# A change to a kernel

A Trainium2 kernel in Tile for eight cores. Each change is traced through the code before it is run; then its result is given, and at the end why.

## The inputs

From the reference program:

~~~python
kernel_name = 'mk_xattn_ffn_d1_seqx_r2_6088c4'
~~~

The reference program's inputs, by name, type and shape, before any split over the cores:

~~~text
x: bfloat16 [2, 2048, 512]
ctx_1024: bfloat16 [2, 128, 512]
mask_Bx1xSxS2_fk0: bfloat16 [2, 1, 2048, 128]
L0_xattn_wq_w: bfloat16 [512, 512]
L0_xattn_wq_b: bfloat16 [512]
L0_xattn_wk_w: bfloat16 [512, 512]
L0_xattn_wk_b: bfloat16 [512]
L0_xattn_wv_w: bfloat16 [512, 512]
L0_xattn_wv_b: bfloat16 [512]
L0_xattn_wo_w: bfloat16 [512, 512]
L0_xattn_wo_b: bfloat16 [512]
L0_ffn_w_freq_real: bfloat16 [512, 512]
L0_ffn_w_freq_imag: bfloat16 [512, 512]
L0_ffn_bias: bfloat16 [512]
~~~

## The kernel

This version passes the check below.

~~~python
import numpy as np
import concourse.bass as bass
import concourse.tile as tile
from concourse import mybir
from concourse.kernels.custom_comms.operand import get_peer_info
from concourse.libnrt import PhysicalAddress, logical_to_physical_core_id
from concourse.masks import make_identity
BF = mybir.dt.bfloat16
F32 = mybir.dt.float32
ACT = mybir.ActivationFunctionType
ALU = mybir.AluOpType
ENG = mybir.EngineType
D = 512
H = 16
HD = 32
ROWS = 512
KEYS = 128
N_CORES = 8
TINY = 1e-36
WARM = 8
LOAD = dict(
    x0=2800, x1=2800, wq=4400, cs=4800, x2=5600, x3=5600, bqk=5650, wk=7200, ms=7950, wv=9550,
    wr=11150, ft=11750, wi=13350, bo=13750, gt=15350, wo=16950, bf=17350,
)
EPS = 1e-5
def input_shard_spec():
    rows = ("core_b", "hbm")
    return {
        "x": ("core_a", rows, None),
        "ctx_1024": ("core_a", None, None),
        "mask_Bx1xSxS2_fk0": ("core_a", None, rows, None),
    }
def _bf16(a):
    import jax.numpy as jnp
    return np.asarray(jnp.asarray(a.astype(np.float32)).astype(jnp.bfloat16))
def _tables():
    k = np.arange(D)
    ang = 2.0 * np.pi * ((k[:, None] * k[None, :]) % D) / D
    C, S = np.cos(ang), np.sin(ang)
    f = np.zeros((4, 128, 2, 2, 192))
    g = np.zeros((2, 128, 4, 512))
    for nb in range(4):
        for par in range(2):
            n = slice(nb * 128 + par, nb * 128 + 128, 2)
            t = np.concatenate([S[:256, n], C[:256, n], -S[:256, n]], axis=1)
            f[nb, :, :, par] = t.reshape(2, 128, 192).transpose(1, 0, 2)
    for jh in range(2):
        j = slice(jh * 256, jh * 256 + 256)
        t = np.concatenate([C[:, j], -S[:, j]], axis=1) / D
        g[jh] = t.reshape(4, 128, 512).transpose(1, 0, 2)
    return _bf16(f), _bf16(g)
ORDER = [
    "ct", "st0", "st1", "rs0", "xh0", "rs1", "xt0", "xh1", "st2", "xe0:ACT", "xt1", "pb", "rs2",
    "pbe:ACT", "q0", "cte:DVE", "st3", "xh2", "xe1:ACT", "q0e:ACT", "k", "mt", "ke:DVE", "rs3",
    "xt2", "xh3", "mte:ACT", "s1", "s0", "e1", "q1", "xe2:DVE", "nz1", "e0", "xt3", "nz0",
    "q1e:ACT", "fr1", "pc1:Pool", "xe3:ACT", "fi0", "v", "ve:ACT", "s3", "pc0:Pool", "q3", "fr0",
    "pa0:Pool", "pa1:Pool", "e3", "nz3", "pb1:Pool", "s2", "fi1", "q3e:ACT", "e2", "q2", "pv1",
    "nz2", "pa3:Pool", "q2e:ACT", "pc3:DVE", "s5", "pb3:Pool", "u00", "xb1", "s4", "u10", "e5",
    "rc1", "pc2:DVE", "pv3", "pb2:Pool", "nz5", "rc3", "u01", "pb0:Pool", "nt1", "s7", "pa2:Pool",
    "e4", "nt3", "ue0:ACT", "pc5:Pool", "nz4", "pv2", "pb5:Pool", "e7", "rc2", "pc4:Pool", "pv0",
    "u11", "pa5:DVE", "rc0", "nt2", "ue1:ACT", "pa4:Pool", "nz7", "nt0", "s6", "a1", "e6", "pv5",
    "pb4:Pool", "m", "rc5", "pv4", "pb7:Pool", "nz6", "rc4", "ae1:ACT", "pc7:Pool", "me:ACT", "b1",
    "nt5", "nt4", "pa7:DVE", "a2", "pv7", "xb2", "ae2:ACT", "x11", "ga", "xb0", "rc7", "a0", "b2",
    "pa6:DVE", "xf1:DVE", "pb6:DVE", "nt7", "pc6:DVE", "ag", "ae0:ACT", "b0", "x12", "pv6", "x10",
    "xf0:Pool", "rc6", "nt6", "c2", "ce2:ACT", "c0", "a3", "ce0:ACT", "ae3:DVE", "c1", "mo2", "mo0",
    "xb3", "ce1:DVE", "b3", "nm0", "d0", "nm2", "mo1", "sq0", "x13", "l20", "c3", "r20", "xf2:Pool",
    "sq2", "xf3:Pool", "l22", "y0", "nm1", "d2", "sq1", "ce3:DVE", "mo3", "l21", "d1", "r22", "nm3",
    "y2", "sq3", "r21", "d3", "y1", "z0", "l23", "z1", "o0", "z2", "r23", "y3", "z3", "o3", "o1",
    "o2",
]
class Plan:
    def __init__(self):
        self.t = {}
    def add(self, name, eng, dur, deps=(), emit=None, at=0, take=None, give=(), alt=None):
        assert name not in self.t, name
        self.t[name] = dict(
            name=name, eng=eng, dur=dur, deps=list(deps), emit=emit, at=at, take=take,
            give=list(give), alt=alt,
        )
    def order(self):
        assert {e.split(":")[0] for e in ORDER} == set(self.t)
        return ORDER
def kernel(tc, ins, outs):
    nc = tc.nc
    x = ins["x"][:, :, :][0].rearrange("(t p) d -> p t d", p=128)
    ctx = ins["ctx_1024"][:, :, :][0]
    mask = ins["mask_Bx1xSxS2_fk0"][:, :, :, :][0, 0].rearrange("(t p) k -> p t k", p=128)
    out = outs[0][:, :, :].rearrange("b s d -> (b s) d")
    ftab_np, gtab_np = _tables()
    ftab = nc.inline_tensor(ftab_np, name="ftab")
    gtab = nc.inline_tensor(gtab_np, name="gtab")
    def wview(name):
        return ins[name][:, :].rearrange("(kb p) d -> p kb d", p=128)
    with (
        tc.tile_pool(name="const", bufs=1) as cp,
        tc.tile_pool(name="work", bufs=2) as wp,
        tc.tile_pool(name="small", bufs=4) as sp,
        tc.tile_pool(name="psc", bufs=2, space=bass.MemoryType.PSUM) as psc,
        tc.tile_pool(name="pctx", bufs=2, space=bass.MemoryType.PSUM) as pctx,
        tc.tile_pool(name="pgen", bufs=2, space=bass.MemoryType.PSUM) as pgen,
        tc.manual_schedule(
            engines={ENG.PE, ENG.Activation, ENG.DVE, ENG.Pool, ENG.SP}
        ),
    ):
        xs = cp.tile([128, 4, D], BF, name="xs")
        cs = cp.tile([128, D], BF, name="cs")
        bqk = cp.tile([8, 128], BF, name="bqk")
        wk = cp.tile([128, 4, D], BF, name="wk")
        wq = cp.tile([128, 4, D], BF, name="wq")
        ms = cp.tile([128, 4, KEYS], BF, name="ms")
        wv = cp.tile([128, 4, D], BF, name="wv")
        bv = cp.tile([1, D], BF, name="bv")
        wr = cp.tile([128, 4, D], BF, name="wr")
        wi = cp.tile([128, 4, D], BF, name="wi")
        bo = cp.tile([128, D], BF, name="bo")
        bf = cp.tile([128, D], BF, name="bf")
        ft = cp.tile([128, 2, 2, 192], BF, name="ft")
        gt = cp.tile([128, 4, 512], BF, name="gt")
        wo = cp.tile([128, 4, D], BF, name="wo")
        nc.sync.dma_start(xs[:, 0:2], x[:, 0:2])
        nc.scalar.dma_start(wq[:], wview("L0_xattn_wq_w"))
        nc.scalar.preload_act_table_set("natural_log_exp_and_others")
        nc.sync.dma_start(cs[:], ctx[:, :])
        nc.sync.dma_start(xs[:, 2:4], x[:, 2:4])
        nc.sync.dma_start(bqk[0:4, :], ins["L0_xattn_wq_b"][:].rearrange("(a b) -> a b", b=128))
        nc.sync.dma_start(bqk[4:8, :], ins["L0_xattn_wk_b"][:].rearrange("(a b) -> a b", b=128))
        nc.sync.dma_start(wk[:], wview("L0_xattn_wk_w"))
        nc.sync.dma_start(ms[:], mask)
        nc.sync.dma_start(bv[:], ins["L0_xattn_wv_b"][:].rearrange("(a b) -> a b", a=1))
        nc.sync.dma_start(wv[:], wview("L0_xattn_wv_w"))
        def load_freq(t, name):
            w = wview(name)
            nc.gpsimd.memset(t[0:1, 0], 0.0)
            nc.sync.dma_start(t[1:128, 0], w[1:128, 0])
            nc.sync.dma_start(t[:, 1:4], w[:, 1:4])
        load_freq(wr, "L0_ffn_w_freq_real")
        pid = nc.sync.partition_id()
        nc.sync.dma_start(
            ft[:], ftab[:, :, :, :, :][bass.ds(pid // 2, 1)].rearrange("a p k r n -> (a p) k r n")
        )
        load_freq(wi, "L0_ffn_w_freq_imag")
        nc.sync.dma_start(bo[:], ins["L0_xattn_wo_b"][:].partition_broadcast(128))
        nc.sync.dma_start(
            gt[:], gtab[:, :, :, :][bass.ds(pid % 2, 1)].rearrange("a p k n -> (a p) k n")
        )
        nc.sync.dma_start(wo[:], wview("L0_xattn_wo_w"))
        nc.sync.dma_start(bf[:], ins["L0_ffn_bias"][:].partition_broadcast(128))
        tiny = cp.tile([128, 128], BF, name="tiny")
        nc.vector.memset(tiny[:], TINY)
        epst = cp.tile([128, 1], F32, name="epst")
        nc.vector.memset(epst[:], EPS)
        mean_w = cp.tile([128, 1], BF, name="mean_w")
        nc.vector.memset(mean_w[:], -1.0 / D)
        one = cp.tile([1, 128], BF, name="one")
        nc.vector.memset(one[:], 1.0)
        va = cp.tile([128, H, HD + 1], BF, name="va")
        nc.vector.memset(va[:], 1.0)
        ident = cp.tile([128, 128], BF, name="ident")
        make_identity(nc, ident[:])
        def keep_warm(n):
            w = psc.tile([128, 512], F32, name="warm", tag="sps")
            for _ in range(n):
                nc.tensor.matmul(
                    w[:], tiny[:], va[:].rearrange("p h d -> p (h d)")[:, 0:512],
                    start=True, stop=True,
                )
        def transposes(src, pool=pgen, tag="gen"):
            pt = pool.tile([128, len(src), 128], BF, name="pt", tag=tag)
            for i, s in enumerate(src):
                nc.tensor.transpose(pt[:, i], s, ident[:])
            return pt
        def blocks(ap):
            return [ap[:, i * 128 : (i + 1) * 128] for i in range(4)]
        def phys(logical):
            return PhysicalAddress.from_phys(logical_to_physical_core_id(logical))
        def engines(src, dst):
            return bin(get_peer_info(src, dst).peer_dma_mask).count("1")
        def sb(name, shape, dtype=BF):
            return cp.tile(shape, dtype, name=name)
        bT = sb("bT", [128, 8], F32)
        cT = sb("cT", [128, 4, KEYS])
        xh = sb("xh", [128, 4, D])
        xT = sb("xT", [128, 4, ROWS])
        qT = sb("qT", [128, 4, ROWS])
        kT = sb("kT", [128, 4, KEYS])
        mT = sb("mT", [128, 4, 128])
        xb = sb("xb", [128, 4, D], F32)
        ctl = sb("ctl", [128, 4, D])
        x1 = sb("x1", [128, 4, D])
        x1b = sb("x1b", [128, 4, D], F32)
        ys = sb("ys", [128, 4, D])
        sdr = sb("sdr", [128, 2, 2, D])
        sdi = sb("sdi", [128, 2, 2, D])
        uT = sb("uT", [128, 4, 256])
        msl = sb("msl", [128, 256])
        mall = sb("mall", [128, N_CORES, 256])
        rx = sb("rx", [128, 4, N_CORES - 1, D])
        P = Plan()
        ps, tl = {}, {}
        def small(name):
            tl[name] = sp.tile([128, 1], F32, name=name, tag=name.rstrip("0123456789"))
            return tl[name]
        def copy_out(dst, src):
            def emit(eng):
                if eng == "ACT":
                    nc.scalar.copy(dst(), src())
                else:
                    nc.vector.tensor_copy(dst(), src())
            return emit
        def evac(name, src, dst, dep=None, act=478, dve=331, view=lambda ap: ap, first="ACT"):
            d = {"ACT": act, "DVE": dve}
            P.add(
                name, first, d[first], [dep or src],
                copy_out(dst, lambda: view(ps[src][:])), give=[src], alt=d,
            )
        def transpose_piece(name, src, pool=pgen, tag="gen"):
            def emit():
                ps[name] = transposes(src(), pool, tag)
            return emit
        P.add("ct", "PE", 430, emit=transpose_piece("ct", lambda: blocks(cs)), at=LOAD["cs"], take="gen")
        evac("cte", "ct", lambda: cT[:])
        def emit():
            ps["pb"] = pctx.tile([128, 8], BF, name="pb", tag="cps")
            nc.tensor.transpose(ps["pb"][:], bqk[:], ident[0:8, 0:8])
        P.add("pb", "PE", 60, emit=emit, at=LOAD["bqk"], take="cps")
        evac("pbe", "pb", lambda: bT[:], act=58, dve=70)
        def emit():
            ps["k"] = pgen.tile([128, 4, KEYS], F32, name="kps", tag="gen")
            for d in range(4):
                for k in range(4):
                    nc.tensor.matmul(
                        ps["k"][:, d], wk[:, k, d * 128 : (d + 1) * 128], cT[:, k],
                        start=(k == 0), stop=(k == 3),
                    )
        P.add("k", "PE", 986, ["cte"], emit, at=LOAD["wk"], take="gen")
        def add_bias(dst, src, b0, n, width):
            nc.vector.tensor_tensor(
                dst, src, bT[:, b0 : b0 + n].unsqueeze(2).broadcast_to([128, n, width]), ALU.add
            )
        def bias_evac(name, src, dst, b0, n, width, first):
            def emit(eng):
                if eng == "DVE":
                    add_bias(dst, ps[src][:], b0, n, width)
                else:
                    for i in range(n):
                        nc.scalar.activation(
                            dst[:, i], ps[src][:, i], ACT.Identity, bias=bT[:, b0 + i : b0 + i + 1]
                        )
            d = {"DVE": 602, "ACT": n * (144 + int(width * 0.833))}
            P.add(name, first, d[first], [src, "pbe"], emit, give=[src], alt=d)
        bias_evac("ke", "k", kT[:], 4, 4, KEYS, "DVE")
        def emit():
            ps["v"] = pgen.tile([128, D], F32, name="vps", tag="gen")
            for k in range(4):
                nc.tensor.matmul(ps["v"][:], cT[:, k], wv[:, k], start=(k == 0), stop=False)
            nc.tensor.matmul(ps["v"][:], one[:], bv[:], start=False, stop=True)
        P.add("v", "PE", 1310, ["cte"], emit, at=LOAD["wv"], take="gen")
        evac(
            "ve", "v", lambda: va[:, :, 0:HD], dve=602,
            view=lambda ap: ap.rearrange("p (h d) -> p h d", h=H),
        )
        P.add(
            "mt", "PE", 264, emit=transpose_piece("mt", lambda: [ms[:, t] for t in range(4)], pctx, "cps"),
            at=LOAD["ms"], take="cps",
        )
        evac("mte", "mt", lambda: mT[:])
        for t in range(4):
            def emit(t=t):
                st = sp.tile([128, 6], F32, name="st", tag="st")
                nc.vector.bn_stats(st[:], xs[:, t])
                tl["mv", t] = sp.tile([128, 2], F32, name="mv", tag="mv")
                nc.vector.bn_aggr(tl["mv", t][:], st[:])
            P.add(f"st{t}", "DVE", 810, emit=emit, at=LOAD[f"x{t}"])
            def emit(t=t):
                nc.scalar.activation(small(f"lnx{t}")[:], tl["mv", t][:, 1:2], ACT.Ln, bias=epst[:])
                nc.scalar.activation(small(f"rsx{t}")[:], tl[f"lnx{t}"][:], ACT.Exp, scale=-0.5)
            P.add(f"rs{t}", "ACT", 430, [f"st{t}"], emit)
            def emit(t=t):
                nc.vector.tensor_scalar(
                    xh[:, t], xs[:, t], tl["mv", t][:, 0:1], tl[f"rsx{t}"][:], ALU.subtract, ALU.mult
                )
            P.add(f"xh{t}", "DVE", 323, [f"rs{t}"], emit)
            P.add(
                f"xt{t}", "PE", 264, [f"xh{t}"],
                transpose_piece(f"xt{t}", lambda t=t: blocks(xh[:, t]), pctx, "cps"), take="cps",
            )
            evac(f"xe{t}", f"xt{t}", lambda t=t: xT[:, :, t * 128 : (t + 1) * 128])
        def q_piece(name, r0, n, blks):
            def emit():
                ps[name] = pgen.tile([128, len(blks), n], F32, name="qps", tag="gen")
                for i, db in enumerate(blks):
                    for k in range(4):
                        nc.tensor.matmul(
                            ps[name][:, i], wq[:, k, db * 128 : (db + 1) * 128], xT[:, k, r0 : r0 + n],
                            start=(k == 0), stop=(k == 3),
                        )
            P.add(
                name, "PE", 1050, [f"xe{t}" for t in range(r0 // 128, (r0 + n) // 128)], emit,
                at=LOAD["wq"], take="gen",
            )
        q_piece("q0", 0, 128, range(4))
        bias_evac("q0e", "q0", qT[:, :, 0:128], 0, 4, 128, "DVE")
        q_piece("q1", 128, 128, range(4))
        bias_evac("q1e", "q1", qT[:, :, 128:256], 0, 4, 128, "DVE")
        q_piece("q2", 256, 256, range(0, 2))
        bias_evac("q2e", "q2", qT[:, 0:2, 256:512], 0, 2, 256, "ACT")
        q_piece("q3", 256, 256, range(2, 4))
        bias_evac("q3e", "q3", qT[:, 2:4, 256:512], 2, 2, 256, "ACT")
        for t in range(4):
            P.add(
                f"xb{t}", "Pool", 1105, [], at=LOAD["bo"],
                emit=lambda t=t: nc.gpsimd.tensor_tensor(xb[:, t], xs[:, t], bo[:], ALU.add),
            )
        for nm, w, sd in (("r", wr, sdr), ("i", wi, sdi)):
            for par, op in enumerate((ALU.add, ALU.subtract)):
                P.add(
                    f"f{nm}{par}", "DVE", 602, [], at=LOAD["w" + nm],
                    emit=lambda w=w, sd=sd, par=par, op=op: nc.vector.tensor_tensor(
                        sd[:, par], w[:, 0:2], w[:, 2:4], op
                    ),
                )
        for op in range(2):
            for o in range(2):
                def emit(op=op, o=o):
                    if o == 0:
                        ps[f"u{op}0"] = pgen.tile([128, 2, 2, 64, 2], F32, name="ups", tag="gen")
                    c = op * 2 + o
                    ob = slice(c * 128, (c + 1) * 128)
                    for par in range(2):
                        dst = ps[f"u{op}0"][:, o, :, :, par]
                        for k in range(2):
                            nc.tensor.matmul(
                                dst, sdr[:, par, k, ob], ft[:, k, par, 64:192],
                                start=(k == 0), stop=False,
                            )
                        for k in range(2):
                            nc.tensor.matmul(
                                dst, sdi[:, par, k, ob], ft[:, k, par, 0:128],
                                start=False, stop=(k == 1),
                            )
                deps = ["fr0", "fr1", "fi0", "fi1"] if o == 0 else [f"u{op}0"]
                P.add(
                    f"u{op}{o}", "PE", 470, deps, emit, at=LOAD["ft"], take="gen" if o == 0 else None
                )
            evac(
                f"ue{op}", f"u{op}0", lambda op=op: uT[:, op * 2 : op * 2 + 2], dep=f"u{op}1", dve=602,
                view=lambda ap: ap.rearrange("p o c n r -> p o (c n r)"),
            )
        def emit():
            ps["m"] = pgen.tile([128, 256], F32, name="mps", tag="gen")
            for o in range(4):
                nc.tensor.matmul(ps["m"][:], uT[:, o, 0:128], gt[:, o, 0:256], start=(o == 0), stop=False)
                nc.tensor.matmul(ps["m"][:], uT[:, o, 128:256], gt[:, o, 256:512], start=False, stop=(o == 3))
        P.add("m", "PE", 1048, ["ue0", "ue1"], emit, at=LOAD["gt"], take="gen")
        evac("me", "m", lambda: msl[:], act=264, dve=335)
        cc_of = []
        def emit():
            cc = cc_of[0]
            for arm in tc.SwitchCoreId([ENG.Pool], n=128):
                rank = arm.logical % N_CORES
                base = arm.logical - rank
                nrecv = 0
                for off in range(1, N_CORES):
                    to = phys(base + (rank + off) % N_CORES)
                    peer = get_peer_info(arm.pa, to)
                    cc.remote_dma(
                        mall[:, rank], msl[:], remote_sem=cc.sems[0],
                        pid=peer.peer_pid, routing_id=peer.peer_routing_id,
                        dma_engine_mask=peer.peer_dma_mask, local_sem=cc.sems[5],
                    )
                    nrecv += engines(to, arm.pa)
                nc.gpsimd.tensor_copy(mall[:, rank], msl[:])
                cc.wait_inc(cc.sems[0], nrecv, acquire=[mall[:]])
        P.add("ga", "Pool", 1000, ["me"], emit)
        P.add("ag", "AG", 3500, ["ga"])
        for i in range(8):
            t, gp = divmod(i, 2)
            def emit(i=i, t=t, gp=gp):
                ps[f"s{i}"] = psc.tile([128, 2, 4, 128], F32, name="sps", tag="sps")
                for blk in range(4):
                    for g in range(2):
                        pr = slice((gp * 2 + g) * 32, (gp * 2 + g) * 32 + 32)
                        nc.tensor.matmul(
                            ps[f"s{i}"][:, g, blk], kT[pr, blk], qT[pr, blk, t * 128 : (t + 1) * 128],
                            start=True, stop=True,
                        )
            q = {0: ["q0e"], 1: ["q1e"], 2: ["q2e", "q3e"], 3: ["q2e", "q3e"]}[t]
            P.add(f"s{i}", "PE", 373, ["ke"] + q, emit, take="sps")
            def emit(i=i):
                tl[f"e{i}"] = wp.tile([128, 8, 128], BF, name="e", tag="e", bufs=8)
                nc.scalar.activation(
                    tl[f"e{i}"][:], ps[f"s{i}"][:].rearrange("p g b r -> p (g b) r"),
                    ACT.Exp, scale=float(HD) ** -0.5,
                )
            P.add(f"e{i}", "ACT", 904, [f"s{i}"], emit)
            def emit(i=i, t=t):
                tl[f"nz{i}"] = wp.tile([128, 8, 128], BF, name="nz", tag="nz", bufs=8)
                nc.vector.scalar_tensor_tensor(
                    tl[f"nz{i}"][:], ps[f"s{i}"][:].rearrange("p g b r -> p (g b) r"), 0.0,
                    mT[:, t].unsqueeze(1).broadcast_to([128, 8, 128]),
                    ALU.not_equal, ALU.mult,
                )
                tl[f"p{i}"] = wp.tile([128, 8, 128], BF, name="p", tag="p", bufs=8)
            P.add(f"nz{i}", "DVE", 1135, [f"e{i}", "mte"], emit, give=[f"s{i}"])
            for nm, a, b, first in (("pa", 0, 2, "DVE"), ("pb", 2, 4, "Pool"), ("pc", 4, 8, "Pool")):
                def emit(eng, i=i, a=a, b=b):
                    e = nc.vector if eng == "DVE" else nc.gpsimd
                    e.tensor_tensor(
                        tl[f"p{i}"][:, a:b], tl[f"e{i}"][:, a:b], tl[f"nz{i}"][:, a:b], ALU.mult
                    )
                d = {"DVE": 67 + (b - a) * 67, "Pool": 60 + (b - a) * 262}
                P.add(f"{nm}{i}", first, d[first], [f"nz{i}"], emit, alt=d)
            def emit(i=i, gp=gp):
                cps = ps[f"pv{i}"] = pctx.tile([128, 4, 2, HD + 1], F32, name="cps", tag="cps")
                vg = va[:].rearrange("p (b r) d -> p b r d", r=4)[:, :, gp * 2 : gp * 2 + 2]
                nc.tensor.matmul(cps[:], tiny[:], vg, start=True, stop=False, skip_group_check=True)
                for g in range(2):
                    for blk in range(4):
                        nc.tensor.matmul(
                            cps[:, blk, g], tl[f"p{i}"][:, g * 4 + blk], vg[:, blk, g],
                            start=False, stop=(g == 1 and blk == 3), skip_group_check=True,
                        )
            P.add(f"pv{i}", "PE", 436, [f"pa{i}", f"pb{i}", f"pc{i}", "ve"], emit, take="cps")
            def emit(i=i):
                tl[f"rc{i}"] = sp.tile([128, 4, 2], F32, name="rc", tag="rc")
                nc.vector.reciprocal(tl[f"rc{i}"][:], ps[f"pv{i}"][:, :, :, HD])
            P.add(f"rc{i}", "DVE", 115, [f"pv{i}"], emit)
            def emit(i=i, t=t, gp=gp):
                nc.vector.tensor_tensor(
                    ctl[:, t].rearrange("p (b r d) -> p b r d", b=4, r=4)[:, :, gp * 2 : gp * 2 + 2],
                    ps[f"pv{i}"][:, :, :, 0:HD],
                    tl[f"rc{i}"][:].unsqueeze(3).broadcast_to([128, 4, 2, HD]),
                    ALU.mult,
                )
            P.add(f"nt{i}", "DVE", 335, [f"rc{i}"], emit, give=[f"pv{i}"])
        def send(t):
            cc = cc_of[0]
            for arm in tc.SwitchCoreId([ENG.Pool, ENG.SP], n=128):
                rank = arm.logical % N_CORES
                base = arm.logical - rank
                root = phys(base)
                if t == 0:
                    nsent = sum(
                        engines(arm.pa, phys(base + (rank + off) % N_CORES))
                        for off in range(1, N_CORES)
                    )
                    cc.wait_inc(
                        cc.sems[5], nsent, acquire_for_writing=[msl[:]], block_collective=True
                    )
                if rank:
                    peer = get_peer_info(arm.pa, root)
                    cc.remote_dma(
                        rx[:, t, rank - 1], ys[:, t], remote_sem=cc.sems[1 + t],
                        pid=peer.peer_pid, routing_id=peer.peer_routing_id,
                        dma_engine_mask=peer.peer_dma_mask,
                    )
                else:
                    total = sum(engines(phys(base + r_), root) for r_ in range(1, N_CORES))
                    cc.wait_inc(cc.sems[1 + t], total, acquire=[rx[:, t]])
                    ov = out.rearrange("(c t p) d -> t p c d", t=4, p=128)
                    nc.sync.dma_start(ov[t][:, 0], ys[:, t])
                    nc.sync.dma_start(ov[t][:, 1:8], rx[:, t])
        for t in range(4):
            P.add(
                f"a{t}", "PE", 264, [f"nt{2 * t}", f"nt{2 * t + 1}"],
                transpose_piece(f"a{t}", lambda t=t: blocks(ctl[:, t])), take="gen",
            )
            tl[f"ae{t}"] = cp.tile([128, 4, 128], BF, name=f"cTt{t}")
            evac(f"ae{t}", f"a{t}", lambda t=t: tl[f"ae{t}"][:])
            def emit(t=t):
                ps[f"b{t}"] = pgen.tile([128, D], F32, name="ops", tag="gen")
                for k in range(4):
                    nc.tensor.matmul(
                        ps[f"b{t}"][:], tl[f"ae{t}"][:, k], wo[:, k], start=(k == 0), stop=(k == 3)
                    )
            P.add(f"b{t}", "PE", 1052, [f"ae{t}"], emit, at=LOAD["wo"], take="gen")
            P.add(
                f"x1{t}", "DVE", 602, [f"b{t}", f"xb{t}"],
                lambda t=t: nc.vector.tensor_tensor(x1[:, t], ps[f"b{t}"][:], xb[:, t], ALU.add),
                give=[f"b{t}"],
            )
            P.add(
                f"xf{t}", "Pool", 1105, [f"x1{t}"],
                lambda eng, t=t: (nc.vector if eng == "DVE" else nc.gpsimd).tensor_tensor(
                    x1b[:, t], x1[:, t], bf[:], ALU.add
                ),
                at=LOAD["bf"], alt={"Pool": 1105, "DVE": 602},
            )
            P.add(
                f"c{t}", "PE", 264, [f"x1{t}"],
                transpose_piece(f"c{t}", lambda t=t: blocks(x1[:, t])), take="gen",
            )
            tl[f"ce{t}"] = cp.tile([128, 4, 128], BF, name=f"x1T{t}")
            evac(f"ce{t}", f"c{t}", lambda t=t: tl[f"ce{t}"][:])
            def emit(t=t):
                ps[f"mo{t}"] = pctx.tile([128, 1], F32, name="nmean_ps", tag="cps")
                for k in range(4):
                    nc.tensor.matmul(
                        ps[f"mo{t}"][:], tl[f"ce{t}"][:, k], mean_w[:], start=(k == 0), stop=(k == 3)
                    )
            P.add(f"mo{t}", "PE", 76, [f"ce{t}"], emit, take="cps")
            P.add(
                f"nm{t}", "ACT", 52, [f"mo{t}"],
                lambda t=t: nc.scalar.copy(small(f"nmean{t}")[:], ps[f"mo{t}"][:]), give=[f"mo{t}"],
            )
            def emit(t=t):
                junk = wp.tile([128, D], BF, name="junk")
                nc.scalar.activation(
                    junk[:], x1[:, t], ACT.Square, bias=tl[f"nmean{t}"][:],
                    accum_out=small(f"ssd{t}")[:],
                )
            P.add(f"sq{t}", "ACT", 740, [f"nm{t}"], emit)
            P.add(
                f"l2{t}", "ACT", 188, [f"sq{t}"],
                lambda t=t: nc.scalar.activation(
                    small(f"lny{t}")[:], tl[f"ssd{t}"][:], ACT.Ln, bias=epst[:], scale=1.0 / D
                ),
            )
            P.add(
                f"r2{t}", "ACT", 95, [f"l2{t}"],
                lambda t=t: nc.scalar.activation(
                    small(f"rsy{t}")[:], tl[f"lny{t}"][:], ACT.Exp, scale=-0.5
                ),
            )
            def emit(t=t):
                ps[f"d{t}"] = pgen.tile([128, D], F32, name="yps", tag="gen")
                for k in range(4):
                    nc.tensor.matmul(
                        ps[f"d{t}"][:], tl[f"ce{t}"][:, k],
                        mall[:, 2 * k : 2 * k + 2].rearrange("p a f -> p (a f)"),
                        start=(k == 0), stop=(k == 3),
                    )
            P.add(f"d{t}", "PE", 1052, [f"ce{t}", "ag"], emit, take="gen")
            P.add(
                f"y{t}", "DVE", 663, [f"d{t}", f"r2{t}", f"xf{t}"],
                lambda t=t: nc.vector.scalar_tensor_tensor(
                    ys[:, t], ps[f"d{t}"][:], tl[f"rsy{t}"][:], x1b[:, t], ALU.mult, ALU.add
                ),
                give=[f"d{t}"],
            )
            P.add(
                f"z{t}", "Pool", 350, [f"y{t}"] + ([f"z{t - 1}"] if t else []),
                lambda t=t: send(t),
            )
            P.add(f"o{t}", "OUT", 2900, [f"z{t}"])
        keep_warm(WARM)
        with tc.collective(
            replica_groups=[list(range(N_CORES))], shared_outs=[mall[:], rx[:]], sems=6
        ) as cc:
            cc_of.append(cc)
            for entry in P.order():
                name, _, eng = entry.partition(":")
                piece = P.t[name]
                if piece["alt"]:
                    piece["emit"](eng or piece["eng"])
                elif piece["emit"]:
                    piece["emit"]()
~~~

## The check

Each version is built for the chip and then run in the instruction-level simulator with its race detector on. The run must end, and the outputs must be finite and agree with the reference within bounds. A version can fail by a data race, a semaphore race, a deadlock, NaN or inf, wrong values, a read of memory that it has not written, or a refusal by the build. The simulator fills memory that was never written with NaN and refuses most reads of bytes that still belong to an earlier tile. Tile gives a tile its slot at its first write; tiles of one tag take their slots in the order in which the code first writes them, while other ready work may be reordered; a deadlock over slots is found when the kernel is built.

## Change 1, to the kernel above

~~~diff
--- before.py
+++ after.py
@@ -17,11 +17,19 @@
 KEYS = 128
 N_CORES = 8
 TINY = 1e-36
+SAFE = 60.0
 WARM = 8
-LOAD = dict(
-    x0=2800, x1=2800, wq=4400, cs=4800, x2=5600, x3=5600, bqk=5650, wk=7200, ms=7950, wv=9550,
-    wr=11150, ft=11750, wi=13350, bo=13750, gt=15350, wo=16950, bf=17350,
+LOADS = (
+    ("x01", 2048), ("wq", 4096), ("cs", 1024), ("x23", 2048), ("bqk", 256), ("wk", 4096),
+    ("ms", 1024), ("wr", 4096), ("ft", 1536), ("wi", 4096), ("wv", 4096), ("gt", 4096), ("bo", 1024),
+    ("wo", 4096), ("bf", 1024),
 )
+LOAD = {}
+_bytes = 0
+for _name, _size in LOADS:
+    _bytes += _size * 128
+    LOAD[_name] = 2000 + _bytes // 360
+LOAD.update(x0=LOAD["x01"], x1=LOAD["x01"], x2=LOAD["x23"], x3=LOAD["x23"])
 EPS = 1e-5
 def input_shard_spec():
     rows = ("core_b", "hbm")
@@ -50,23 +58,24 @@
         g[jh] = t.reshape(4, 128, 512).transpose(1, 0, 2)
     return _bf16(f), _bf16(g)
 ORDER = [
-    "ct", "st0", "st1", "rs0", "xh0", "rs1", "xt0", "xh1", "st2", "xe0:ACT", "xt1", "pb", "rs2",
-    "pbe:ACT", "q0", "cte:DVE", "st3", "xh2", "xe1:ACT", "q0e:ACT", "k", "mt", "ke:DVE", "rs3",
-    "xt2", "xh3", "mte:ACT", "s1", "s0", "e1", "q1", "xe2:DVE", "nz1", "e0", "xt3", "nz0",
-    "q1e:ACT", "fr1", "pc1:Pool", "xe3:ACT", "fi0", "v", "ve:ACT", "s3", "pc0:Pool", "q3", "fr0",
-    "pa0:Pool", "pa1:Pool", "e3", "nz3", "pb1:Pool", "s2", "fi1", "q3e:ACT", "e2", "q2", "pv1",
-    "nz2", "pa3:Pool", "q2e:ACT", "pc3:DVE", "s5", "pb3:Pool", "u00", "xb1", "s4", "u10", "e5",
-    "rc1", "pc2:DVE", "pv3", "pb2:Pool", "nz5", "rc3", "u01", "pb0:Pool", "nt1", "s7", "pa2:Pool",
-    "e4", "nt3", "ue0:ACT", "pc5:Pool", "nz4", "pv2", "pb5:Pool", "e7", "rc2", "pc4:Pool", "pv0",
-    "u11", "pa5:DVE", "rc0", "nt2", "ue1:ACT", "pa4:Pool", "nz7", "nt0", "s6", "a1", "e6", "pv5",
-    "pb4:Pool", "m", "rc5", "pv4", "pb7:Pool", "nz6", "rc4", "ae1:ACT", "pc7:Pool", "me:ACT", "b1",
-    "nt5", "nt4", "pa7:DVE", "a2", "pv7", "xb2", "ae2:ACT", "x11", "ga", "xb0", "rc7", "a0", "b2",
-    "pa6:DVE", "xf1:DVE", "pb6:DVE", "nt7", "pc6:DVE", "ag", "ae0:ACT", "b0", "x12", "pv6", "x10",
-    "xf0:Pool", "rc6", "nt6", "c2", "ce2:ACT", "c0", "a3", "ce0:ACT", "ae3:DVE", "c1", "mo2", "mo0",
-    "xb3", "ce1:DVE", "b3", "nm0", "d0", "nm2", "mo1", "sq0", "x13", "l20", "c3", "r20", "xf2:Pool",
-    "sq2", "xf3:Pool", "l22", "y0", "nm1", "d2", "sq1", "ce3:DVE", "mo3", "l21", "d1", "r22", "nm3",
-    "y2", "sq3", "r21", "d3", "y1", "z0", "l23", "z1", "o0", "z2", "r23", "y3", "z3", "o3", "o1",
-    "o2",
+    "st1", "st0", "rs1", "rs0", "xh1", "xt1", "xh0", "st3", "ct", "xt0", "xe1:ACT", "st2",
+    "cte:ACT", "rs3", "pb", "pbe:ACT", "q1", "q1e:DVE", "k", "xh3", "xe0:ACT", "rs2", "mt", "q0",
+    "xh2", "mte:DVE", "fr0", "xt3", "ke:ACT", "xt2", "kq:ACT", "s2", "xe3:DVE", "xe2:DVE", "s3",
+    "q2", "e2", "q0e:DVE", "e3", "q3", "qq1:Pool", "q2e:ACT", "fi0", "nz2", "mb", "qq0:Pool",
+    "pb2:Pool", "nz3", "q3e:ACT", "qq2:ACT", "fi1", "s4", "fr1", "pc2:Pool", "e4", "pa2:DVE", "s7",
+    "pc3:Pool", "nz4", "e7", "v", "s0", "xb1", "ve:ACT", "nz7", "qq3:ACT", "pv2", "rc2", "u00",
+    "pa4:Pool", "e0", "pb7:DVE", "pa3:Pool", "nt2", "nz0", "s6", "pc7:Pool", "e6", "u01", "pa7:DVE",
+    "qn", "nz6", "qnm", "pb3:Pool", "ue0:ACT", "s5", "pv3", "kn", "rc3", "pv7", "knm", "rc7",
+    "pb0:Pool", "s1", "pa0:Pool", "pc4:Pool", "u10", "e5", "nt3", "nt7", "e1", "u11", "pc0:Pool",
+    "ue1:ACT", "bd", "fl", "nz5", "fle", "nz1", "pb6:Pool", "pv0", "m", "pb4:Pool", "rc0",
+    "pc5:DVE", "pa5:Pool", "a1", "pa6:Pool", "pv4", "nt0", "pb5:Pool", "if", "pv5", "rc4",
+    "pc6:Pool", "ae1:ACT", "me:ACT", "rc5", "nt4", "pa1:Pool", "pb1:Pool", "b1", "pv6", "nt5", "a2",
+    "pc1:DVE", "pv1", "x11", "ae2:DVE", "rc6", "ga", "c1", "rc1", "b2", "nt1", "ce1:ACT", "xb2",
+    "a0", "xb3", "nt6", "xb0", "mo1", "ag", "x12", "nm1", "a3", "ae0:ACT", "ae3:ACT", "sq1", "l21",
+    "b0", "x10", "b3", "x13", "r21", "d1", "c0", "xf1:Pool", "ce0:ACT", "mo0", "nm0", "y1", "z1",
+    "c3", "sq0", "ce3:DVE", "l20", "r20", "d0", "mo3", "i1", "xf0:DVE", "y0", "c2", "xf3:DVE",
+    "nm3", "z0", "ce2:ACT", "mo2", "i0", "d3", "xf2:DVE", "sq3", "l23", "nm2", "r23", "o1", "y3",
+    "o0", "sq2", "z3", "d2", "l22", "i3", "r22", "o3", "y2", "z2", "i2", "o2",
 ]
 class Plan:
     def __init__(self):
@@ -95,6 +104,7 @@
         tc.tile_pool(name="const", bufs=1) as cp,
         tc.tile_pool(name="work", bufs=2) as wp,
         tc.tile_pool(name="small", bufs=4) as sp,
+        tc.tile_pool(name="redo", bufs=1) as rp,
         tc.tile_pool(name="psc", bufs=2, space=bass.MemoryType.PSUM) as psc,
         tc.tile_pool(name="pctx", bufs=2, space=bass.MemoryType.PSUM) as pctx,
         tc.tile_pool(name="pgen", bufs=2, space=bass.MemoryType.PSUM) as pgen,
@@ -120,31 +130,46 @@
         nc.sync.dma_start(xs[:, 0:2], x[:, 0:2])
         nc.scalar.dma_start(wq[:], wview("L0_xattn_wq_w"))
         nc.scalar.preload_act_table_set("natural_log_exp_and_others")
-        nc.sync.dma_start(cs[:], ctx[:, :])
-        nc.sync.dma_start(xs[:, 2:4], x[:, 2:4])
-        nc.sync.dma_start(bqk[0:4, :], ins["L0_xattn_wq_b"][:].rearrange("(a b) -> a b", b=128))
-        nc.sync.dma_start(bqk[4:8, :], ins["L0_xattn_wk_b"][:].rearrange("(a b) -> a b", b=128))
-        nc.sync.dma_start(wk[:], wview("L0_xattn_wk_w"))
-        nc.sync.dma_start(ms[:], mask)
-        nc.sync.dma_start(bv[:], ins["L0_xattn_wv_b"][:].rearrange("(a b) -> a b", a=1))
-        nc.sync.dma_start(wv[:], wview("L0_xattn_wv_w"))
         def load_freq(t, name):
             w = wview(name)
             nc.gpsimd.memset(t[0:1, 0], 0.0)
             nc.sync.dma_start(t[1:128, 0], w[1:128, 0])
             nc.sync.dma_start(t[:, 1:4], w[:, 1:4])
-        load_freq(wr, "L0_ffn_w_freq_real")
-        pid = nc.sync.partition_id()
-        nc.sync.dma_start(
-            ft[:], ftab[:, :, :, :, :][bass.ds(pid // 2, 1)].rearrange("a p k r n -> (a p) k r n")
-        )
-        load_freq(wi, "L0_ffn_w_freq_imag")
-        nc.sync.dma_start(bo[:], ins["L0_xattn_wo_b"][:].partition_broadcast(128))
-        nc.sync.dma_start(
-            gt[:], gtab[:, :, :, :][bass.ds(pid % 2, 1)].rearrange("a p k n -> (a p) k n")
-        )
-        nc.sync.dma_start(wo[:], wview("L0_xattn_wo_w"))
-        nc.sync.dma_start(bf[:], ins["L0_ffn_bias"][:].partition_broadcast(128))
+        pid = []
+        def load(name):
+            if name == "cs":
+                nc.sync.dma_start(cs[:], ctx[:, :])
+            elif name == "x23":
+                nc.sync.dma_start(xs[:, 2:4], x[:, 2:4])
+            elif name == "bqk":
+                nc.sync.dma_start(bqk[0:4, :], ins["L0_xattn_wq_b"][:].rearrange("(a b) -> a b", b=128))
+                nc.sync.dma_start(bqk[4:8, :], ins["L0_xattn_wk_b"][:].rearrange("(a b) -> a b", b=128))
+            elif name == "wk":
+                nc.sync.dma_start(wk[:], wview("L0_xattn_wk_w"))
+            elif name == "ms":
+                nc.sync.dma_start(ms[:], mask)
+            elif name == "wv":
+                nc.sync.dma_start(bv[:], ins["L0_xattn_wv_b"][:].rearrange("(a b) -> a b", a=1))
+                nc.sync.dma_start(wv[:], wview("L0_xattn_wv_w"))
+            elif name == "wr":
+                load_freq(wr, "L0_ffn_w_freq_real")
+                pid.append(nc.sync.partition_id())
+            elif name == "wi":
+                load_freq(wi, "L0_ffn_w_freq_imag")
+            elif name == "ft":
+                tab = ftab[:, :, :, :, :][bass.ds(pid[0] // 2, 1)]
+                nc.sync.dma_start(ft[:], tab.rearrange("a p k r n -> (a p) k r n"))
+            elif name == "gt":
+                tab = gtab[:, :, :, :][bass.ds(pid[0] % 2, 1)]
+                nc.sync.dma_start(gt[:], tab.rearrange("a p k n -> (a p) k n"))
+            elif name == "bo":
+                nc.sync.dma_start(bo[:], ins["L0_xattn_wo_b"][:].partition_broadcast(128))
+            elif name == "bf":
+                nc.sync.dma_start(bf[:], ins["L0_ffn_bias"][:].partition_broadcast(128))
+            elif name == "wo":
+                nc.sync.dma_start(wo[:], wview("L0_xattn_wo_w"))
+        for name, _ in LOADS:
+            load(name)
         tiny = cp.tile([128, 128], BF, name="tiny")
         nc.vector.memset(tiny[:], TINY)
         epst = cp.tile([128, 1], F32, name="epst")
@@ -155,6 +180,12 @@
         nc.vector.memset(one[:], 1.0)
         va = cp.tile([128, H, HD + 1], BF, name="va")
         nc.vector.memset(va[:], 1.0)
+        heads = cp.tile([128, 64], BF, name="heads")
+        nc.gpsimd.memset(heads[:], 0.0)
+        for g in range(4):
+            nc.gpsimd.memset(heads[g * 32 : g * 32 + 32, g:64:20], 1.0)
+        ones = cp.tile([128, 128], BF, name="ones")
+        nc.vector.memset(ones[:], 1.0)
         ident = cp.tile([128, 128], BF, name="ident")
         make_identity(nc, ident[:])
         def keep_warm(n):
@@ -193,6 +224,13 @@
         sdi = sb("sdi", [128, 2, 2, D])
         uT = sb("uT", [128, 4, 256])
         msl = sb("msl", [128, 256])
+        qq = sb("qq", [128, 4, ROWS])
+        kk = sb("kk", [128, 4, KEYS])
+        mb = sb("mb", [128, 4, KEYS])
+        peak = sb("peak", [16, 4], F32)
+        bad16 = sb("bad16", [16, 1])
+        flag = sb("flag", [1, 2], F32)
+        flag_i = sb("flag_i", [1, 1], mybir.dt.int32)
         mall = sb("mall", [128, N_CORES, 256])
         rx = sb("rx", [128, 4, N_CORES - 1, D])
         P = Plan()
@@ -207,10 +245,10 @@
                 else:
                     nc.vector.tensor_copy(dst(), src())
             return emit
-        def evac(name, src, dst, dep=None, act=478, dve=331, view=lambda ap: ap, first="ACT"):
+        def evac(name, src, dst, dep=None, act=478, dve=331, view=lambda ap: ap, first="ACT", also=()):
             d = {"ACT": act, "DVE": dve}
             P.add(
-                name, first, d[first], [dep or src],
+                name, first, d[first], [dep or src, *also],
                 copy_out(dst, lambda: view(ps[src][:])), give=[src], alt=d,
             )
         def transpose_piece(name, src, pool=pgen, tag="gen"):
@@ -373,6 +411,119 @@
                 cc.wait_inc(cc.sems[0], nrecv, acquire=[mall[:]])
         P.add("ga", "Pool", 1000, ["me"], emit)
         P.add("ag", "AG", 3500, ["ga"])
+        def square(name, src, dst, dep, n):
+            def emit(eng):
+                if eng == "ACT":
+                    nc.scalar.activation(dst(), src(), ACT.Square)
+                else:
+                    e = nc.vector if eng == "DVE" else nc.gpsimd
+                    e.tensor_tensor(dst(), src(), src(), ALU.mult)
+            P.add(name, "Pool", 1105, [dep], emit, alt={"Pool": 1105, "ACT": 569, "DVE": 335})
+        square("kq", lambda: kT[:], lambda: kk[:], "ke", 512)
+        square("qq0", lambda: qT[:, :, 0:128], lambda: qq[:, :, 0:128], "q0e", 512)
+        square("qq1", lambda: qT[:, :, 128:256], lambda: qq[:, :, 128:256], "q1e", 512)
+        square("qq2", lambda: qT[:, 0:2, 256:512], lambda: qq[:, 0:2, 256:512], "q2e", 512)
+        square("qq3", lambda: qT[:, 2:4, 256:512], lambda: qq[:, 2:4, 256:512], "q3e", 512)
+        def norms(name, src, n, deps, dur, col):
+            def emit():
+                ps[name] = pgen.tile([16, n], F32, name="nps", tag="gen")
+                for k in range(4):
+                    nc.tensor.matmul(
+                        ps[name][:], heads[:, k * 16 : k * 16 + 16], src[:, k],
+                        start=(k == 0), stop=(k == 3),
+                    )
+            P.add(name, "PE", dur, deps, emit, take="gen")
+            def emit():
+                nc.vector.tensor_reduce(
+                    peak[:, col : col + 1], ps[name][:], mybir.AxisListType.X, ALU.max
+                )
+            P.add(name + "m", "DVE", 70 + int(n * 1.04), [name], emit, give=[name])
+        norms("kn", kk, KEYS, ["kq"], 230, 0)
+        norms("qn", qq, ROWS, [f"qq{i}" for i in range(4)], 870, 1)
+        P.add(
+            "mb", "DVE", 602, [], at=LOAD["ms"],
+            emit=lambda: nc.vector.scalar_tensor_tensor(
+                mb[:], ms[:], 0.0, ms[:], ALU.not_equal, ALU.not_equal
+            ),
+        )
+        def emit():
+            nc.vector.tensor_tensor(peak[:, 2:3], peak[:, 0:1], peak[:, 1:2], ALU.mult)
+            nc.vector.tensor_scalar(
+                bad16[:], peak[:, 2:3], float(SAFE * SAFE * HD), 0.0, ALU.is_le, ALU.is_equal
+            )
+        P.add("bd", "DVE", 250, ["knm", "qnm"], emit)
+        def emit():
+            ps["fl"] = pctx.tile([1, 128], F32, name="fps", tag="cps")
+            for t in range(4):
+                nc.tensor.matmul(ps["fl"][:], ones[:, 0:1], mb[:, t], start=(t == 0), stop=False)
+            nc.tensor.matmul(ps["fl"][:], bad16[:], ones[0:16], start=False, stop=True)
+        P.add("fl", "PE", 300, ["bd", "mb"], emit, take="cps")
+        def emit():
+            nc.vector.tensor_reduce(flag[:, 0:1], ps["fl"][:], mybir.AxisListType.X, ALU.max)
+            nc.vector.tensor_scalar(flag_i[:], flag[:, 0:1], 0.0, None, ALU.is_gt)
+        P.add("fle", "DVE", 330, ["fl"], emit, give=["fl"])
+        bad = []
+        def redo():
+            for i in range(8):
+                t, gp = divmod(i, 2)
+                s_ps = psc.tile([128, 8, 128], F32, name="redo_s", tag="sps")
+                for blk in range(4):
+                    for g in range(2):
+                        pr = slice((gp * 2 + g) * 32, (gp * 2 + g) * 32 + 32)
+                        nc.tensor.matmul(
+                            s_ps[:, g * 4 + blk], qT[pr, blk, t * 128 : (t + 1) * 128], kT[pr, blk],
+                            start=True, stop=True,
+                        )
+                sm = rp.tile([128, 8, 128], F32, name="sm")
+                nc.vector.scalar_tensor_tensor(
+                    sm[:], s_ps[:], float(HD) ** -0.5,
+                    ms[:, t].unsqueeze(1).broadcast_to([128, 8, 128]), ALU.mult, ALU.mult,
+                )
+                zs = rp.tile([128, 8, 128], F32, name="zs")
+                nc.vector.tensor_scalar(zs[:], sm[:], 0.0, -1e9, ALU.is_equal, ALU.mult)
+                nc.vector.tensor_tensor(sm[:], sm[:], zs[:], ALU.add)
+                r = rp.tile([128, 3, 8], F32, name="r")
+                nc.vector.tensor_reduce(r[:, 0], sm[:], mybir.AxisListType.X, ALU.max)
+                nc.vector.tensor_tensor(
+                    sm[:], sm[:], r[:, 0].unsqueeze(2).broadcast_to([128, 8, 128]), ALU.subtract
+                )
+                nc.scalar.activation(sm[:], sm[:], ACT.Exp)
+                nc.vector.tensor_reduce(r[:, 1], sm[:], mybir.AxisListType.X, ALU.add)
+                nc.vector.reciprocal(r[:, 2], r[:, 1])
+                pn = rp.tile([128, 8, 128], BF, name="pn")
+                nc.vector.tensor_tensor(
+                    pn[:], sm[:], r[:, 2].unsqueeze(2).broadcast_to([128, 8, 128]), ALU.mult
+                )
+                p_ps = pgen.tile([128, 8, 128], BF, name="redo_p", tag="gen")
+                for j in range(8):
+                    nc.tensor.transpose(p_ps[:, j], pn[:, j], ident[:])
+                pt = rp.tile([128, 8, 128], BF, name="pt")
+                nc.scalar.copy(pt[:], p_ps[:])
+                c_ps = pgen.tile([128, 4, 2, HD], F32, name="redo_c", tag="gen")
+                for blk in range(4):
+                    for g in range(2):
+                        nc.tensor.matmul(
+                            c_ps[:, blk, g], pt[:, g * 4 + blk], va[:, blk * 4 + gp * 2 + g, 0:HD],
+                            start=True, stop=True,
+                        )
+                if gp == 0:
+                    cn = rp.tile([128, D], BF, name="cn")
+                nc.scalar.copy(
+                    cn[:].rearrange("p (b r d) -> p b r d", b=4, r=4)[:, :, gp * 2 : gp * 2 + 2], c_ps[:]
+                )
+                if gp == 1:
+                    nc.scalar.copy(tl[f"ae{t}"][:, 0], transposes(blocks(cn))[:])
+        def emit():
+            v = nc.values_load(
+                flag_i[0:1, 0:1], engines=[ENG.PE, ENG.Activation, ENG.DVE], min_val=0, max_val=1,
+                skip_runtime_bounds_check_because="the flag is the result of a comparison",
+            )
+            bad.append(v)
+            with tc.If(v != 0):
+                redo()
+        P.add(
+            "if", "IF", 800, ["fle", "q0e", "q1e", "q2e", "q3e", "ke", "ve"], emit, take="sps", give=["if"]
+        )
         for i in range(8):
             t, gp = divmod(i, 2)
             def emit(i=i, t=t, gp=gp):
@@ -433,26 +584,20 @@
                     ALU.mult,
                 )
             P.add(f"nt{i}", "DVE", 335, [f"rc{i}"], emit, give=[f"pv{i}"])
+        order = []
         def send(t):
             cc = cc_of[0]
+            order.append(t)
             for arm in tc.SwitchCoreId([ENG.Pool, ENG.SP], n=128):
                 rank = arm.logical % N_CORES
                 base = arm.logical - rank
                 root = phys(base)
-                if t == 0:
-                    nsent = sum(
-                        engines(arm.pa, phys(base + (rank + off) % N_CORES))
-                        for off in range(1, N_CORES)
-                    )
-                    cc.wait_inc(
-                        cc.sems[5], nsent, acquire_for_writing=[msl[:]], block_collective=True
-                    )
                 if rank:
                     peer = get_peer_info(arm.pa, root)
                     cc.remote_dma(
                         rx[:, t, rank - 1], ys[:, t], remote_sem=cc.sems[1 + t],
                         pid=peer.peer_pid, routing_id=peer.peer_routing_id,
-                        dma_engine_mask=peer.peer_dma_mask,
+                        dma_engine_mask=peer.peer_dma_mask, local_sem=cc.sems[5],
                     )
                 else:
                     total = sum(engines(phys(base + r_), root) for r_ in range(1, N_CORES))
@@ -460,18 +605,31 @@
                     ov = out.rearrange("(c t p) d -> t p c d", t=4, p=128)
                     nc.sync.dma_start(ov[t][:, 0], ys[:, t])
                     nc.sync.dma_start(ov[t][:, 1:8], rx[:, t])
+                if len(order) == 4:
+                    n = sum(
+                        engines(arm.pa, phys(base + (rank + off) % N_CORES)) for off in range(1, N_CORES)
+                    )
+                    if rank:
+                        n += 4 * engines(arm.pa, root)
+                    cc.wait_inc(
+                        cc.sems[5], n, acquire_for_writing=[msl[:], ys[:]], block_collective=True
+                    )
         for t in range(4):
             P.add(
                 f"a{t}", "PE", 264, [f"nt{2 * t}", f"nt{2 * t + 1}"],
                 transpose_piece(f"a{t}", lambda t=t: blocks(ctl[:, t])), take="gen",
             )
-            tl[f"ae{t}"] = cp.tile([128, 4, 128], BF, name=f"cTt{t}")
-            evac(f"ae{t}", f"a{t}", lambda t=t: tl[f"ae{t}"][:])
+            tl[f"ae{t}"] = cp.tile([128, 2, 4, 128], BF, name=f"cTt{t}")
+            evac(
+                f"ae{t}", f"a{t}",
+                lambda t=t: tl[f"ae{t}"][:, bass.ds(bad[0], 1)].rearrange("p a b k -> p (a b) k"),
+                also=["if"],
+            )
             def emit(t=t):
                 ps[f"b{t}"] = pgen.tile([128, D], F32, name="ops", tag="gen")
                 for k in range(4):
                     nc.tensor.matmul(
-                        ps[f"b{t}"][:], tl[f"ae{t}"][:, k], wo[:, k], start=(k == 0), stop=(k == 3)
+                        ps[f"b{t}"][:], tl[f"ae{t}"][:, 0, k], wo[:, k], start=(k == 0), stop=(k == 3)
                     )
             P.add(f"b{t}", "PE", 1052, [f"ae{t}"], emit, at=LOAD["wo"], take="gen")
             P.add(
@@ -539,10 +697,10 @@
                 give=[f"d{t}"],
             )
             P.add(
-                f"z{t}", "Pool", 350, [f"y{t}"] + ([f"z{t - 1}"] if t else []),
-                lambda t=t: send(t),
-            )
-            P.add(f"o{t}", "OUT", 2900, [f"z{t}"])
+                f"z{t}", "Pool", 350, [f"y{t}"], lambda t=t: send(t),
+            )
+            P.add(f"i{t}", "IN", 2420, [f"z{t}"])
+            P.add(f"o{t}", "OUT", 2900, [f"i{t}"])
         keep_warm(WARM)
         with tc.collective(
             replica_groups=[list(range(N_CORES))], shared_outs=[mall[:], rx[:]], sems=6
~~~

### Trace

1. The diff in order.
   - `LOADS` replaces the literal `LOAD` table. It feeds only planning numbers and the DMA issue order.
   - `ORDER` is rewritten, with new pieces `kq`, `qq*`, `mb`, `kn`, `knm`, `qn`, `qnm`, `bd`, `fl`, `fle`, `if`, `i*`.
   - A pool `redo` with `bufs=1` is added.
   - The loads move into `load(name)`.
   - New constants are `heads` and `ones`; new buffers are `qq`, `kk`, `mb`, `peak`, `bad16`, `flag`, `flag_i`.
   - `evac` gains `also`.
   - Squares, norms (tag "gen"), the flag (tag "cps") and `redo()` (tags "sps" and "gen", inside `tc.If`) are added.
   - `send` moves the wait on `sems[5]` to the fourth call, and root sends gain `local_sem=cc.sems[5]`.
   - `ae{t}` becomes `[128, 2, 4, 128]`, written at `bass.ds(bad[0], 1)`.

2. Loads. Does `pid[0]` exist before `ft`? `wr` precedes `ft` and `gt` in `LOADS`, and its branch runs `pid.append(nc.sync.partition_id())`. Each of cs, x23, bqk, wk, ms, wr, ft, wi, wv, gt, bo, wo and bf has a branch; x01 and wq are issued above. All weight tiles still have a writer. `load_freq` still clears `t[0:1, 0]` on Pool.

3. `heads`: `heads[g*32:g*32+32, g:64:20]` sets columns g, g+20, g+40, g+60. The block for k is columns 16k to 16k+15, and column 20k+g is entry 4k+g of that block. So k=0 gives heads 0..3 and k=3 gives 12..15; each quadrant's 32 rows sum into one head. The memsets start at partitions 0, 32, 64 and 96, and are written before `norms` reads them.

4. Norms and flag. `qn` is `[16, 512]` F32, 2048 bytes, one bank; `kn` is 512 bytes. Each group starts at k=0 and stops at k=3. `peak` columns 0 and 1 are written by `knm` and `qnm`, and `bd` follows both in `ORDER`. `fl` starts at t=0, adds four mask matmuls and closes with `bad16` against `ones[0:16]`, K=16 on both sides. `mb` computes (ms != 0) != ms, zero for a 0/1 mask. `flag_i` gets 0 or 1. All PSUM reads are on DVE with one PSUM input, which is legal.

5. `ae{t}`: does `b{t}` read bytes never written? With the flag 0, `bad[0]` = 0 and the evacuation fills half 0, which `b{t}` reads as `[:, 0, k]`. With the flag 1, `redo` fills half 0 and the evacuation goes to half 1. `values_load` names PE, Activation and DVE, which covers both evacuating engines and every engine used in `redo`. `bad` is appended in `if`; `ae1:ACT` comes after it. This suspicion closes.

6. Semaphore 5. A nonzero rank sends `msl` seven times and `ys` four times to the root. The wait expects `n` = the engines of seven peers plus `4 * engines(arm.pa, root)`. Rank 0 sends only the seven. `z` runs in the order 1, 0, 3, 2; `len(order) == 4` is reached at z2, after all four sends. The removed early wait only protected `msl` from later writes, and none occur. `sems[1 + t]` has one wait per t. Counts agree.

7. SBUF in bytes per partition, each tile rounded to 32.
   - Loaded tiles 39680; constants 2272; `sb` buffers 93856, of which `rx` is 28672.
   - `ae` 8192; `ce` 4096; `e`, `nz`, `p` 49152; `junk` 2048; small tags 9 × 4 × 32 = 1152.
   - `redo`: sm 4096, zs 4096, r 96, pn 2048, pt 2048, cn 1024 = 13408.
   - Total 213856. The Trainium skill's SBUF page gives 224 KiB less a 16 KiB descriptor scratch, about 208 KiB (212992). The sum is 864 bytes above that figure with rounding, and slightly below it without. The exact limit and rounding cannot be settled here, so this is a real but uncertain refusal.

8. PSUM slots at `if`. psc holds 2 × 4096 bytes (four banks), pctx two banks, pgen two banks, so tag "gen" has exactly two slots. Is one free when `redo` needs it? The relevant stretch of `ORDER` is: `"u11"`, `"pc0:Pool"`, `"ue1:ACT"`, ..., `"m"`, ..., `"a1"`, `"pa6:Pool"`, `"pv4"`, `"nt0"`, `"pb5:Pool"`, `"if"`, `"pv5"`, `"rc4"`, `"pc6:Pool"`, `"ae1:ACT"`, `"me:ACT"`.
   - Before `m`, earlier gen tiles are drained: `ve`, `qnm`, `knm`, `ue0` and `ue1` have been issued.
   - `m` writes `ps["m"] = pgen.tile(...)`: slot one. `a1` writes its transposes with the default `pool=pgen, tag="gen"`: slot two.
   - The only reader of `m` is `me`, and the only reader of `a1` is `ae1`. Both are emitted after `if`.

9. Inside `redo`, first trip (i=0): `s_ps` takes tag sps; all eight `nz` pieces precede `if`, so those slots can free. Then `p_ps = pgen.tile([128, 8, 128], BF, name="redo_p", tag="gen")` is first written by a PE transpose. It needs a slot of tag "gen", and `m` and `a1` hold both. `me` and `ae1` are ACT instructions behind the If on the ACT stream. Inside the If, ACT must run `nc.scalar.copy(pt[:], p_ps[:])`, which waits for that same transpose. PE waits for ACT's later piece, and ACT waits for PE: a cycle.

10. Could `me` be moved ahead of the If? `tc.manual_schedule` names PE, Activation, DVE, Pool and SP, and the pieces are emitted in `ORDER`, so on ACT the If stays first. `ae1` cannot move in any case: it writes the tile whose half 0 `redo` also writes. The plan declares `take="sps", give=["if"]` for `if`, with nothing for "gen", so the order was formed without these slots. Does it help that the branch is skipped when the flag is 0? Slots are assigned over the traced instructions at build, so the skipped branch does not break the cycle.

11. Remaining places: c_ps is 1024 bytes; `s_ps` spans two banks with each matmul of 128 columns inside one; `z` pieces only use SP and Pool. Nothing further stands out.

12. Weighing: the slot cycle on tag "gen" follows from the printed order and two buffers, on every input. The space total is close to the limit and unresolved, so it ranks second as a build refusal. The forecast is that the build will find a deadlock at the first gen tile of `redo`, held by `m` and `a1`.

Verdict before the run: it deadlocks (chance of passing: 13 in 100).

### Result

The version was refused by the build.

~~~text
ValueError: Not enough space for pool "redo" with 13.09375 kb per partition, max_allocated=0 in MemoryType.SB. There was 12.09375 kb per partition left
Pool allocated at kernel.py:135
~~~

## Trying a fix

Step 7 found it: the message's 13.09375 kb is its 13408 bytes for `redo`, against 12.09375 kb left, 1024 short. `zs` holds only a mask term, so BF frees 2048. The "gen" cycle of steps 8 and 9 would follow; the drained "sps" slots supply `redo` instead.

~~~diff
--- before.py
+++ after.py
@@ -480,5 +480,5 @@
                     ms[:, t].unsqueeze(1).broadcast_to([128, 8, 128]), ALU.mult, ALU.mult,
                 )
-                zs = rp.tile([128, 8, 128], F32, name="zs")
+                zs = rp.tile([128, 8, 128], BF, name="zs")
                 nc.vector.tensor_scalar(zs[:], sm[:], 0.0, -1e9, ALU.is_equal, ALU.mult)
                 nc.vector.tensor_tensor(sm[:], sm[:], zs[:], ALU.add)
@@ -495,10 +495,10 @@
                     pn[:], sm[:], r[:, 2].unsqueeze(2).broadcast_to([128, 8, 128]), ALU.mult
                 )
-                p_ps = pgen.tile([128, 8, 128], BF, name="redo_p", tag="gen")
+                p_ps = psc.tile([128, 8, 128], BF, name="redo_p", tag="sps")
                 for j in range(8):
                     nc.tensor.transpose(p_ps[:, j], pn[:, j], ident[:])
                 pt = rp.tile([128, 8, 128], BF, name="pt")
                 nc.scalar.copy(pt[:], p_ps[:])
-                c_ps = pgen.tile([128, 4, 2, HD], F32, name="redo_c", tag="gen")
+                c_ps = psc.tile([128, 4, 2, HD], F32, name="redo_c", tag="sps")
                 for blk in range(4):
                     for g in range(2):
@@ -513,5 +513,5 @@
                 )
                 if gp == 1:
-                    nc.scalar.copy(tl[f"ae{t}"][:, 0], transposes(blocks(cn))[:])
+                    nc.scalar.copy(tl[f"ae{t}"][:, 0], transposes(blocks(cn), psc, "sps")[:])
         def emit():
             v = nc.values_load(
~~~

`redo` shrinks to 11.09375 kb, below the 12.09375 kb left. All eight `nz` pieces precede `if`, so both "sps" slots can drain, and each new tile there is read inside the block before its slot returns. The mask constant rounds to about -1e9 in BF, which leaves the exponentials zero. The dynamic half of `ae` and the If with values on three engines remain untested and are the main risk. Chance of passing: 77 in 100.

The patched version passed the check.

The run confirms that the smaller `zs` and the "sps" slots together build and pass; not run on a chip. It does not prove the slot edits, which were never run alone. The patch cures the space fault, leaving 1024 bytes spare, and gives up only the exactness of the mask constant. "leaves the exponentials zero" is false for a wholly masked row: every term is equal there, so each exponential is one.

## Why change 1 failed

The rule that decides is capacity: the tags of the SBUF pools open at the same time, each counted as its largest tile padded to 32 bytes and multiplied by `bufs`, must fit together in a partition. The Trainium skill's SBUF page gives about 208 KiB usable. Before the change there was no `redo` pool, and the other pools were 10752 bytes smaller, mainly without `qq`, `kk`, `mb` and the doubled `ae{t}`. That left 23136 bytes free by the same count; nothing else protected the space.

On a chip. The build refuses this version, so no program exists and nothing reaches a chip.

The trace in hindsight. Step 7 went wrong in its conclusion, not its sum. It said "The exact limit and rounding cannot be settled here", and step 12 then ranked the refusal second and forecast a deadlock. The 32-byte padding is a stated allocator rule, so the unrounded total was no real alternative, and the padded total already exceeded the 212992 that the step cited. The page gives the limit only as about 208 KiB, so its exact value was open, but a padded sum above that figure made a space refusal the reading to lead the forecast.

Step 6 also has one false word: the removed early wait did not "only" protect `msl` from later writes. With `block_collective=True` it also ran as a Pool wait that held this collective's later sends. Its counts stand, and the refusal does not turn on it.

The second fault, the cycle on tag "gen" in steps 8 to 10, is shown by no result. Its reasoning agrees with the printed code: `m` and `a1` hold both slots, while `ae1:ACT` and `me:ACT` follow `if`. The patched version does not have it, since every PSUM tile of `redo` now uses tag "sps", which the `if` piece declares with `take="sps"`.

To carry over. When a change adds a pool and several full-size buffers to a nearly full SBUF, total every tag times its `bufs` with padding, and treat a padded sum above the usable size as a build refusal rather than a doubt.
